# A change to a kernel

A Trainium2 kernel in raw Bass. Each change is traced through the code before it is run; then its result is given, and at the end why.

## The inputs

From the reference program:

~~~python
kernel_name = 'mk_pixart_seq_d1_seqx_r2_87c654'
~~~

The reference program's inputs, by name, type and shape:

~~~text
x: float32 [16, 224, 512]
cond_1024: float32 [16, 512]
ctx_1024: float32 [16, 750, 512]
L0_xcond_W_mod: float32 [512, 3072]
L0_xcond_b_mod: float32 [3072]
L0_xcond_W_qkv: float32 [512, 1536]
L0_xcond_b_qkv: float32 [1536]
L0_xcond_W_proj: float32 [512, 512]
L0_xcond_b_proj: float32 [512]
L0_xcond_W_qc: float32 [512, 512]
L0_xcond_b_qc: float32 [512]
L0_xcond_W_kvc: float32 [512, 1024]
L0_xcond_b_kvc: float32 [1024]
L0_xcond_W_cproj: float32 [512, 512]
L0_xcond_b_cproj: float32 [512]
L0_xcond_W_mlp1: float32 [512, 2048]
L0_xcond_b_mlp1: float32 [2048]
L0_xcond_W_mlp2: float32 [2048, 512]
L0_xcond_b_mlp2: float32 [512]
~~~

## The kernel

This version passes the check below. Parts that the changes do not touch are left out, as marked.

~~~python
from contextlib import ExitStack
import concourse.bass as bass
from concourse import mybir
ALU = mybir.AluOpType
ACT = mybir.ActivationFunctionType
F32 = mybir.dt.float32
F32R = mybir.dt.float32r
AX_X = mybir.AxisListType.X
P = 128
B, N, H = 16, 224, 512
S = 750
NH, HD = 16, 32
MLP = 4 * H
KC = H // P
HPG = P // HD
QT, QN = 2, N // 2
ST, SN = 6, S // 6
SHALF = (376, S - 376)
TERMS = 3
# ... lines 20 to 22 left out
class Batch:
    def __init__(self, c, i=0):
        self.c, self.i = c, i
        self.par = c % 2
    def plus(self, d):
        return Batch(self.c + d, self.i)
    def index(self):
        return self.i * 2 + self.c
    def n(self, per, k):
        return self.i * (2 * per) + (self.c * per + k)
    def pair(self, per, k=0):
        return self.i * per + ((self.c // 2) * per + k)
def wait(eng, sem, value):
    if not (isinstance(value, int) and value <= 0):
        eng.wait_ge(sem, value)
# ... lines 38 to 41 left out
def alloc(nc, ctx, phase):
    def sb(name, shape, dt=F32):
        return ctx.enter_context(nc.sbuf_tensor(f"{phase}_{name}", shape, dt))
    def ps(name, shape=(P, 512)):
        return ctx.enter_context(nc.psum_tensor(f"{phase}_{name}", list(shape), F32))
# ... lines 47 to 54 left out
    return sb, ps, sem
def constants_phase(nc, ident, select, neg_half, eps):
    with ExitStack() as ctx:
        sb, ps, sem = alloc(nc, ctx, "constants")
# ... lines 59 to 75 left out
def condition_phase(nc, cond_t, w_mod, b_mod, gates, mod_t, ident):
    NM = 6 * H
    with ExitStack() as ctx:
        sb, ps, sem = alloc(nc, ctx, "condition")
# ... lines 80 to 94 left out
        ORDER = [SHIFT_A, SCALE_A, SHIFT_M, SCALE_M, GATE_A, GATE_M]
# ... lines 96 to 107 left out
        def _(act):
            act.wait_ge(cond_in, 16)
            act.activation(c_exp[:], c_in[:], ACT.Exp, scale=-1.0).then_inc(exp_done, 1)
        @block.vector
        def _(dve):
# ... lines 113 to 119 left out
            for n, m in enumerate(ORDER):
                dve.wait_ge(acc_done, n + 1)
                at = slice(m * H, (m + 1) * H)
# ... lines 123 to 129 left out
        def _(pe):
# ... lines 131 to 137 left out
            for n, m in enumerate((SHIFT_A, SCALE_A, SHIFT_M, SCALE_M)):
                for k in range(KC):
                    at = (n * KC + k) * B
                    last = pe.transpose(cols[:, at:at + B], rows[:, m * H + k * P:m * H + (k + 1) * P], ident[0:B, 0:B])
            last.then_inc(cols_done, 1)
def split_weights(nc, phase, parts):
    RING = 4
    with ExitStack() as ctx:
        sb, ps, sem = alloc(nc, ctx, f"{phase}_split")
# ... lines 147 to 175 left out
def load_columns(nc, phase, pairs):
    with ExitStack() as ctx:
        sb, ps, sem = alloc(nc, ctx, f"{phase}_columns")
# ... lines 179 to 185 left out
def self_phase(nc, x, w_qkv, b_qkv_t, w_proj, b_proj, w_qc, b_qc_t, gates, x1, qc, mod_t, ident, select, neg_half, eps):
    with ExitStack() as ctx:
        sb, ps, sem = alloc(nc, ctx, "self")
# ... lines 189 to 206 left out
        kst = sb("kst", [TERMS * HD, 2, HPG, KC, N], F32R)
        qst = sb("qst", [TERMS * HD, 2, HPG, KC, N], F32R)
        vt = sb("vt", [QN, 2, QT, H])
        pr = sb("pr", [QN, 2, QT, N])
        prT = sb("prT", [QN, HPG, QT, N])
        ou = sb("ou", [P, KC, N])
        nmax = sb("nmax", [QN, 2, QT])
# ... lines 214 to 224 left out
        sc_ps = [ps(f"sc_ps{i}") for i in range(2)]
        tr_ps = [ps(f"tr_ps{i}") for i in range(2)]
        pj_ps = [ps(f"pj_ps{i}") for i in range(2)]
# ... lines 228 to 235 left out
        v_ps, v_done = sem("v_ps"), sem("v_done")
        k_stacked = [sem(f"k_stacked{p}") for p in range(2)]
        q_stacked = [sem(f"q_stacked{p}") for p in range(2)]
        scored, maxed, exped, pT_ps, pT_done = (sem(s) for s in ("scored", "maxed", "exped", "pT_ps", "pT_done"))
        pv_done, inverted, rT_ps, rT_done, rb_ps, rb_done, o_done = (sem(s) for s in ("pv_done", "inverted", "rT_ps", "rT_done", "rb_ps", "rb_done", "o_done"))
# ... lines 241 to 257 left out
        def _(sp):
# ... lines 259 to 261 left out
            def stack(b, low_done, dst, sems, users):
                sp.wait_ge(low_done, b.n(2, 2))
                for j in range(HPG):
                    for r in range(TERMS):
                        sp.dma_start(dst[HD * r:HD * r + HD, b.par, j].bitcast(F32),
                                     nat[users[r]][HD * j:HD * j + HD].bitcast(F32)).then_inc(sems[b.par], 16)
# ... lines 268 to 302 left out
        def _(pe):
            def trans_x(b):
                pe.wait_ge(xhat1, b.n(1, 1))
                for c in range(2):
                    for k in range(2):
                        for t in range(QT):
                            at = k * N + t * QN
                            last = pe.transpose(pj_ps[c][:, at:at + QN], x_in[:, t, (2 * c + k) * P:(2 * c + k + 1) * P], ident[0:QN, 0:QN])
                    last.then_inc(xT_ps, 1)
            def channels(c, w, first_chunk, src, done):
                for m in range(2):
                    at = (first_chunk + m) * P
# ... lines 315 to 323 left out
            def score(b, h):
                if h == 0:
                    pe.wait_ge(k_stacked[b.par], b.pair(STACK, STACK))
                    pe.wait_ge(q_stacked[b.par], b.pair(STACK, STACK))
                wait(pe, exped, b.n(NH, h - 1))
                g, j = h // HPG, h % HPG
                for t in range(QT):
                    last = pe.matmul(sc_ps[h % 2][0:QN, t * N:(t + 1) * N], qst[:, b.par, j, g, t * QN:(t + 1) * QN],
                                     kst[:, b.par, j, g, :], start=True, stop=True)
                last.then_inc(scored, 1)
            def trans_p(b, h):
                pe.wait_ge(exped, b.n(NH, h + 1))
                wait(pe, pT_done, b.n(NH, h - 1))
                for kt in range(QT):
                    for t in range(QT):
                        at = kt * N + t * QN
                        last = pe.transpose(tr_ps[h % 2][0:QN, at:at + QN], pr[:, h % 2, t, kt * QN:(kt + 1) * QN], ident[0:QN, 0:QN])
                last.then_inc(pT_ps, 1)
            def pv(b, g):
                pe.wait_ge(pT_done, b.n(NH, HPG * g + HPG))
                if g == 0:
                    pe.wait_ge(v_done, b.n(2, 2))
                wait(pe, o_done, b.n(KC, g))
                for kt in range(QT):
                    for j in range(HPG):
                        ch = g * P + j * HD
                        last = pe.matmul(o_ps[HD * j:HD * j + HD, 0:N], vt[:, b.par, kt, ch:ch + HD], prT[:, j, kt],
                                         start=kt == 0, stop=kt == QT - 1)
                last.then_inc(pv_done, 1)
                pe.wait_ge(inverted, b.n(KC, g + 1))
                wait(pe, rb_done, b.n(KC, g))
                for t in range(QT):
                    last = pe.transpose(r_ps[0:HPG, t * QN:(t + 1) * QN], rinv[:, :, t], ident[0:QN, 0:QN])
                last.then_inc(rT_ps, 1)
            def spread(b, g):
                pe.wait_ge(rT_done, b.n(KC, g + 1))
                pe.matmul(r_ps[:, 0:N], select[:], rT[:], start=True, stop=True).then_inc(rb_ps, 1)
            def trans_y(b):
                pe.wait_ge(xhat2, b.n(1, 1))
                for c in range(2):
                    for k in range(2):
                        for t in range(QT):
                            at = k * N + t * QN
                            last = pe.transpose(pj_ps[c][:, at:at + QN], x_res[:, t, (2 * c + k) * P:(2 * c + k + 1) * P], ident[0:QN, 0:QN])
                    last.then_inc(yT_ps, 1)
            def body(b, att, nxt, prv):
                a, z = b.plus(1), b.plus(-1)
                for h in range(NH):
# ... lines 372 to 384 left out
                    if nxt and h == 2:
                        pe.wait_ge(v_done, b.n(2, 2))
# ... lines 387 to 391 left out
                    if prv and h in (5, 6):
                        if nxt:
                            pe.wait_ge(k_l, a.n(2, h - 4))
                        else:
                            pe.wait_ge(v_done, 2 * B)
# ... lines 397 to 414 left out
                    if nxt and h == 15:
                        for c in range(2):
# ... lines 417 to 420 left out
                            tokens(c, c, wqkv, 2 * H, xT, v_ps)
# ... lines 422 to 429 left out
            for c in range(2):
                pe.wait_ge(q_l, c + 1)
                tokens(c, c, wqkv, 2 * H, xT, v_ps)
            bodies(pe, body)
        @block.vector
        def _(dve):
# ... lines 436 to 448 left out
            def modulate(b):
                wait(dve, xT_l, b.n(1, 0))
                for c in range(2):
                    dve.wait_ge(xT_ps, b.n(2, c + 1))
                    for k in range(2):
                        m = 2 * c + k
                        last = dve.tensor_scalar(xv[:, m], pj_ps[c][:, k * N:(k + 1) * N], mod_t[:, KC + m, bass.ds(b.index(), 1)],
                                                 mod_t[:, m, bass.ds(b.index(), 1)], ALU.mult, ALU.add)
                last.then_inc(xT_v, 1)
            def lows(b, c, high, low, bias, first_chunk):
                dve.wait_ge(high, b.n(2, c + 1))
                for m in range(2):
                    last = dve.scalar_tensor_tensor(out=nat[1][:, 2 * c + m], in0=pj_ps[c][:, m * N:(m + 1) * N],
                                                    scalar=bias[:, first_chunk + m:first_chunk + m + 1],
                                                    in1=nat[0][:, 2 * c + m].bitcast(F32), op0=ALU.add, op1=ALU.subtract)
                last.then_inc(low, 1)
            def add_bias(b, t):
                dve.wait_ge(proj_ps, b.n(2, t + 1))
                wait(dve, x1_out, b.n(32, 0))
                dve.tensor_tensor(y[:, t], pj_ps[t][0:QN, :], bproj[:], ALU.add).then_inc(proj_done, 1)
# ... lines 469 to 473 left out
            def low_y(b):
                for c in range(2):
                    dve.wait_ge(yT_h, b.n(2, c + 1))
                    dve.tensor_tensor(yT[1][:, 2 * c:2 * c + 2], pj_ps[c][:, 0:2 * N].rearrange("p (m n) -> p m n", m=2),
                                      yT[0][:, 2 * c:2 * c + 2].bitcast(F32), ALU.subtract).then_inc(yT_l, 1)
            def row_max(b, h):
                dve.wait_ge(scored, b.n(NH, h + 1))
                wait(dve, exped, b.n(NH, h - 1))
                dve.tensor_reduce(nmax[:, h % 2], sc_ps[h % 2][0:QN, 0:QT * N].rearrange("p (t k) -> p t k", t=QT), AX_X, ALU.max,
                                  negate=True).then_inc(maxed, 1)
            def copy_p(b, h):
                dve.wait_ge(pT_ps, b.n(NH, h + 1))
                if h % HPG == 0:
                    wait(dve, pv_done, b.n(KC, h // HPG))
                dve.tensor_copy(prT[:, h % HPG], tr_ps[h % 2][0:QN, 0:QT * N].rearrange("p (k t) -> p k t", k=QT)).then_inc(pT_done, 1)
            def invert(b, g):
                dve.wait_ge(exped, b.n(NH, HPG * g + HPG))
                wait(dve, rT_ps, b.n(KC, g))
                dve.reciprocal(rinv[:], rsum[:, g % 2]).then_inc(inverted, 1)
            def normalize(b, g):
                dve.wait_ge(rb_done, b.n(KC, g + 1))
                dve.wait_ge(pv_done, b.n(KC, g + 1))
# ... lines 496 to 498 left out
            def body(b, att, nxt, prv):
                a, z = b.plus(1), b.plus(-1)
                for h in range(NH):
                    if att:
                        row_max(b, h)
                    if h > 0 and att:
                        copy_p(b, h - 1)
                    if h == 0 and prv:
                        copy_p(z, NH - 1)
                        invert(z, KC - 1)
                    if h % HPG == 0 and h > 0 and att:
                        invert(b, h // HPG - 1)
# ... lines 511 to 549 left out
        def _(act):
            def apply_ln(b, src, dst, rs, nm, s_nmr, s_out):
                act.wait_ge(s_nmr, b.n(1, 1))
                for t in range(QT):
                    last = act.activation(dst[:, t], src[:, t], ACT.Identity, bias=nm[:, t:t + 1], scale=rs[:, t:t + 1])
                last.then_inc(s_out, 1)
            def high_x(b):
                act.wait_ge(xT_v, b.n(1, 1))
                wait(act, v_ps, b.n(2, 0))
                act.copy(xT[0][:], xv[:]).then_inc(xT_h, 1)
            def highs(b, c, ready, high, bias, first_chunk):
                act.wait_ge(ready, b.n(2, c + 1))
                for m in range(2):
                    last = act.activation(nat[0][:, 2 * c + m], pj_ps[c][:, m * N:(m + 1) * N], ACT.Identity,
                                          bias=bias[:, first_chunk + m:first_chunk + m + 1])
                last.then_inc(high, 1)
            def copy_v(b, t):
                act.wait_ge(v_ps, b.n(2, t + 1))
                wait(act, pv_done, b.n(KC, -KC))
                act.copy(vt[:, b.par, t], pj_ps[t][0:QN, :]).then_inc(v_done, 1)
            def exps(b, h):
                act.wait_ge(maxed, b.n(NH, h + 1))
                wait(act, pT_ps, b.n(NH, h - 1))
                if h % HPG == 0:
                    wait(act, inverted, b.n(KC, h // HPG - 1))
                for t in range(QT):
                    last = act.activation(pr[:, h % 2, t], sc_ps[h % 2][0:QN, t * N:(t + 1) * N], ACT.Exp,
                                          bias=nmax[:, h % 2, t:t + 1], accum_out=rsum[:, (h // HPG) % 2, h % HPG, t:t + 1])
                last.then_inc(exped, 1)
            def copy_rT(b, g):
                act.wait_ge(rT_ps, b.n(KC, g + 1))
                wait(act, rb_ps, b.n(KC, g))
                act.copy(rT[:], r_ps[0:HPG, 0:N]).then_inc(rT_done, 1)
            def copy_rb(b, g):
                act.wait_ge(rb_ps, b.n(KC, g + 1))
                wait(act, o_done, b.n(KC, g))
                act.copy(rb[:], r_ps[:, 0:N]).then_inc(rb_done, 1)
            def highs_o(b):
                wait(act, c_ps, b.n(2, 0))
                for g in range(KC):
                    act.wait_ge(o_done, b.n(KC, g + 1))
                    act.activation(yT[0][:, g], ou[:, g], ACT.Identity, bias=bqkv[:, 2 * KC + g:2 * KC + g + 1]).then_inc(oT_h, 1)
            def highs_y(b):
                act.wait_ge(proj_ps, b.n(2, 2))
                for c in range(2):
                    act.wait_ge(yT_ps, b.n(2, c + 1))
                    act.copy(yT[0][:, 2 * c:2 * c + 2], pj_ps[c][:, 0:2 * N].rearrange("p (m n) -> p m n", m=2)).then_inc(yT_h, 1)
            def body(b, att, nxt, prv):
                a, z = b.plus(1), b.plus(-1)
                for h in range(NH):
                    if att:
                        exps(b, h)
                    if h == 0 and prv:
                        copy_rT(z, KC - 1)
                    if h % HPG == 0 and h > 0 and att:
                        copy_rT(b, h // HPG - 1)
                    if h == 1 and prv:
                        copy_rb(z, KC - 1)
                    if h % HPG == 1 and h > 1 and att:
                        copy_rb(b, h // HPG - 1)
# ... lines 610 to 615 left out
                    if nxt and h in (4, 5):
                        if h == 4:
                            act.wait_ge(q_stacked[b.par], b.pair(STACK, STACK))
                            wait(act, qc_out, z.n(32, 0))
                        highs(a, h - 4, k_ps, k_h, bqkv, KC + 2 * (h - 4))
                    if nxt and h in (9, 10):
                        if h == 9:
                            act.wait_ge(k_stacked[a.par], a.pair(STACK, STACK))
# ... lines 624 to 628 left out
                    if prv and h in (14, 15):
                        if nxt and h == 14:
                            act.wait_ge(q_stacked[a.par], a.pair(STACK, STACK))
# ... lines 632 to 680 left out
def cross_phase(nc, ctx_in_dram, w_kvc, b_kvc_t, qc, o_dram, ident, select, neg_half, eps):
    with ExitStack() as ctx:
        sb, ps, sem = alloc(nc, ctx, "cross")
# ... lines 684 to 687 left out
        kst = sb("kst", [TERMS * HD, KC, HPG, S], F32R)
        qst = sb("qst", [TERMS * HD, KC, HPG, N], F32R)
        nat = [sb(f"nat_{s}", [P, 2, S], F32R) for s in "hl"]
        cT = [sb(f"cT_{s}", [P, KC, S], F32R) for s in "hl"]
        vt = sb("vt", [SN, 2, ST, H])
        c_in = sb("c_in", [SN, ST, H])
        pr = sb("pr", [QN, 2, QT, S])
        prT = sb("prT", [SN, HPG, ST, N])
        ou = sb("ou", [P, 2, N])
        nmax = sb("nmax", [QN, 2, QT])
        rsum = sb("rsum", [QN, 2, HPG, QT])
        rinv = sb("rinv", [QN, HPG, QT])
        rT = sb("rT", [HPG, N])
        rb = sb("rb", [P, N])
        st = sb("st", [SN, ST, 6])
# ... lines 703 to 713 stand in the diff
        k_ps, k_h, k_l = sem("k_ps"), sem("k_h"), sem("k_l")
        v_ps, v_done = sem("v_ps"), sem("v_done")
        k_stacked = [sem(f"k_stacked{g}") for g in range(KC)]
        q_stacked = [sem(f"q_stacked{g}") for g in range(KC)]
        scored_t = [sem(f"scored_t{t}") for t in range(QT)]
        maxed, exped, pT_ps = sem("maxed"), sem("exped"), sem("pT_ps")
        pT_dve, pT_act = sem("pT_dve"), sem("pT_act")
        pv_done, inverted, rT_ps, rT_done, rb_ps, rb_done, o_done = (sem(s) for s in ("pv_done", "inverted", "rT_ps", "rT_done", "rb_ps", "rb_done", "o_done"))
        o_out = [sem(f"o_out{i}") for i in range(2)]
# ... lines 723 to 732 stand in the diff
            body(Batch(1), True, True, True)
            with eng.Fori(0, (B - 4) // 2) as i:
                body(Batch(2, i), True, True, True)
                body(Batch(3, i), True, True, True)
            body(Batch(B - 2), True, True, True)
            body(Batch(B - 1), True, False, True)
            body(Batch(B), False, False, True)
        def bank_free(eng, b, fill):
            at = ORDER.index(fill)
            if at == 0:
                wait(eng, v_done, b.n(ST, 0))
                return
            kind, *where = ORDER[at - 1]
            if kind == "c":
                eng.wait_ge(cT_l, b.n(ST, where[0] + 1))
            elif kind == "k":
                eng.wait_ge(k_l, b.n(2 * KC, 2 * where[0] + where[1] + 1))
            else:
                eng.wait_ge(v_done, b.n(ST, where[0] + 1))
# ... lines 752 to 754 left out
        def _(sp):
            def load_c(b):
                wait(sp, cT_ps, b.n(ST, 0))
                sp.dma_start(c_in[:], ctx_in_dram[bass.ds(b.index(), 1)].rearrange("a (t p) n -> p (a t) n", p=SN)).then_inc(c_loaded, 16)
            def load_q(b, g):
                wait(sp, scored_t[QT - 1], b.n(NH, HPG * (g + 1) - NH))
                for r, s in enumerate((0, 0, 1)):
                    src = qc[bass.ds(b.index(), 1), s, g * P:(g + 1) * P].rearrange("a (j d) t -> d (a j) t", d=HD)
                    sp.dma_start(qst[HD * r:HD * r + HD, g].bitcast(F32), src).then_inc(q_stacked[g], 16)
            def stack_k(b, g):
                sp.wait_ge(k_l, b.n(2 * KC, 2 * g + 2))
                wait(sp, scored_t[QT - 1], b.n(NH, HPG * (g + 1) - NH))
                for j in range(HPG):
                    for r, s in enumerate((0, 1, 0)):
                        sp.dma_start(kst[HD * r:HD * r + HD, g, j].bitcast(F32),
# ... lines 770 to 786 left out
        def _(pe):
            def fill_(b, fill):
                bank_free(pe, b, fill)
                kind, *where = fill
                if kind == "c":
                    t, = where
                    pe.wait_ge(chat, b.n(2, t // 3 + 1))
                    for k in range(KC):
                        last = pe.transpose(pj_ps[:, k * SN:(k + 1) * SN], c_in[:, t, k * P:(k + 1) * P], ident[0:SN, 0:SN])
                    last.then_inc(cT_ps, 1)
                elif kind == "k":
                    g, half = where
                    pe.wait_ge(cT_l, b.n(ST, ST))
                    c0, cn = HALVES[half]
                    for k in range(KC):
                        last = product(pe, pj_ps[:, 0:cn], tuple(w[:, k, g * P:(g + 1) * P] for w in wkv),
                                       tuple(c[:, k, c0:c0 + cn] for c in cT), k == 0, k == KC - 1)
                    last.then_inc(k_ps, 1)
                else:
                    t, = where
                    pe.wait_ge(cT_l, b.n(ST, ST))
                    for k in range(KC):
                        last = product(pe, pj_ps[0:SN, :], tuple(c[:, k, t * SN:(t + 1) * SN] for c in cT),
                                       tuple(w[:, k, H:2 * H] for w in wkv), k == 0, k == KC - 1)
                    last.then_inc(v_ps, 1)
            def score(b, h):
                g, j = h // HPG, h % HPG
                if j == 0:
                    pe.wait_ge(k_stacked[g], b.n(STACK, STACK))
# ... lines 816 to 847 stand in the diff
                for kt in range(ST):
                    for j in range(HPG):
                        ch = g * P + j * HD
                        last = pe.matmul(or_ps[HD * j:HD * j + HD, 0:N], vt[:, b.par, kt, ch:ch + HD], prT[:, j, kt],
                                         start=kt == 0, stop=kt == ST - 1)
                last.then_inc(pv_done, 1)
                pe.wait_ge(inverted, b.n(KC, g + 1))
                for t in range(QT):
                    last = pe.transpose(or_ps[0:HPG, R0 + t * QN:R0 + (t + 1) * QN], rinv[:, :, t], ident[0:QN, 0:QN])
                last.then_inc(rT_ps, 1)
            def spread(b, g):
                pe.wait_ge(rT_done, b.n(KC, g + 1))
                pe.matmul(or_ps[:, R0:R0 + N], select[:], rT[:], start=True, stop=True).then_inc(rb_ps, 1)
# ... lines 861 to 886 stand in the diff
            def stats(b, half):
                if half == 0:
                    dve.wait_ge(c_loaded, b.n(16, 16))
                at = range(3 * half, 3 * half + 3)
                for t in at:
                    last = dve.bn_stats(st[:, t], c_in[:, t])
                last.then_inc(stats_done, 1)
                dve.wait_ge(stats_done, b.n(2, half + 1))
                dve.memset(turn[:], 0.0)
                for t in at:
                    last = dve.bn_aggr(mv[:, t], st[:, t])
                last.then_inc(mvs, 1)
            def neg_mean(b, half):
                dve.wait_ge(rstd, b.n(2, half + 1))
                at = slice(3 * half, 3 * half + 3)
                dve.scalar_tensor_tensor(out=nm[:, at], in0=mv[:, at, 0], scalar=-1.0, in1=rs[:, at], op0=ALU.mult, op1=ALU.mult).then_inc(nmr, 1)
            def low(b, fill):
                kind, *where = fill
                if kind == "c":
                    t, = where
                    dve.wait_ge(cT_h, b.n(ST, t + 1))
                    at = slice(t * SN, (t + 1) * SN)
                    dve.tensor_tensor(cT[1][:, :, at], pj_ps[:, 0:KC * SN].rearrange("p (k n) -> p k n", k=KC),
                                      cT[0][:, :, at].bitcast(F32), ALU.subtract).then_inc(cT_l, 1)
                if kind == "k":
                    g, half = where
                    c0, cn = HALVES[half]
# ... lines 914 to 930 stand in the diff
                dve.reciprocal(rinv[:], rsum[:, g % 2]).then_inc(inverted, 1)
            def normalize(b, g):
                dve.wait_ge(rb_done, b.n(KC, g + 1))
                wait(dve, o_out[g % 2], b.n(32, 16 * (g // 2)))
                dve.tensor_tensor(ou[:, g % 2], or_ps[:, 0:N], rb[:], ALU.mult).then_inc(o_done, 1)
# ... lines 936 to 957 stand in the diff
                    if far(b) and h in (9, 12):
                        neg_mean(b.plus(2), 0 if h == 9 else 1)
            for half in range(2):
                stats(Batch(0), half)
                neg_mean(Batch(0), half)
            for f in ORDER:
                low(Batch(0), f)
# ... lines 965 to 970 stand in the diff
            def apply_ln(b, half):
                act.wait_ge(nmr, b.n(2, half + 1))
                for t in range(3 * half, 3 * half + 3):
                    last = act.activation(c_in[:, t], c_in[:, t], ACT.Identity, bias=nm[:, t:t + 1], scale=rs[:, t:t + 1])
                last.then_inc(chat, 1)
            def high(b, fill):
                kind, *where = fill
                if kind == "c":
                    t, = where
                    act.wait_ge(cT_ps, b.n(ST, t + 1))
                    if t == 0:
                        wait(act, v_ps, b.n(ST, 0))
                        wait(act, k_ps, b.n(2 * KC, 0))
                    act.copy(cT[0][:, :, t * SN:(t + 1) * SN], pj_ps[:, 0:KC * SN].rearrange("p (k n) -> p k n", k=KC)).then_inc(cT_h, 1)
                elif kind == "k":
                    g, half = where
                    c0, cn = HALVES[half]
                    act.wait_ge(k_ps, b.n(2 * KC, 2 * g + half + 1))
                    if half == 0:
                        if g >= 2:
                            act.wait_ge(k_stacked[g - 2], b.n(STACK, STACK))
# ... lines 992 to 1016 stand in the diff
                act.copy(rT[:], or_ps[0:HPG, R0:R0 + N]).then_inc(rT_done, 1)
            def copy_rb(b, g):
                act.wait_ge(rb_ps, b.n(KC, g + 1))
                wait(act, o_done, b.n(KC, g))
                act.copy(rb[:], or_ps[:, R0:R0 + N]).then_inc(rb_done, 1)
# ... lines 1022 to 1045 stand in the diff
                apply_ln(Batch(0), half)
            for f in ORDER:
# ... lines 1048 to 1053 stand in the diff
            def inverse_std(b, half):
                at = slice(3 * half, 3 * half + 3)
                pool.wait_ge(mvs, b.n(2, half + 1))
                pool.tensor_tensor(ve[:, at], mv[:, at, 1], eps[0:SN, 0:3], ALU.add).then_inc(vareps, 1)
                pool.wait_ge(vareps, b.n(2, half + 1))
                pool.tensor_tensor(rs[:, at], ve[:, at], neg_half[0:SN, 0:3], ALU.pow).then_inc(rstd, 1)
            def store(b, g):
# ... lines 1061 to 1082 left out
def mlp_phase(nc, x1, o_dram, b_vc_t, w_cproj, b_cproj, w_mlp1, b_mlp1_t, w_mlp2, b_mlp2, gates, out, mod_t, ident, neg_half, eps):
# ... lines 1084 to 1086 left out
    with ExitStack() as ctx:
        sb, ps, sem = alloc(nc, ctx, "mlp")
# ... lines 1089 to 1110 left out
        h_ps = [ps(f"h_ps{i}") for i in range(2)]
        a_ps = [ps(f"a_ps{i}") for i in range(2)]
        c_ps = [ps(f"c_ps{i}") for i in range(2)]
        t_ps = [ps(f"t_ps{i}") for i in range(2)]
# ... lines 1115 to 1153 left out
        def _(pe):
# ... lines 1155 to 1161 left out
            def trans_x(b):
                pe.wait_ge(xhat, b.n(1, 1))
                wait(pe, xT_v, b.n(1, 0))
                for c in range(2):
                    for k in range(2):
                        for t in range(QT):
                            at = k * N + t * QN
                            last = pe.transpose(t_ps[c][:, at:at + QN], x_in[:, t, (2 * c + k) * P:(2 * c + k + 1) * P], ident[0:QN, 0:QN])
                    last.then_inc(xT_ps, 1)
            def hidden(b, p):
# ... lines 1172 to 1174 left out
                for m in range(2):
                    at = (2 * p + m) * P
                    for k in range(KC):
                        last = product(pe, h_ps[p % 2][:, m * N:(m + 1) * N], tuple(w[:, k, at:at + P] for w in w1),
# ... lines 1179 to 1208 left out
        def _(dve):
# ... lines 1210 to 1214 left out
            def residual(b, t):
                dve.wait_ge(cp_ps, b.n(2, t + 1))
                wait(dve, summed, b.n(2, -2))
                dve.tensor_tensor(x2[:, b.par, t], c_ps[t][0:QN, :], bcp[:], ALU.add).then_inc(cp_done, 1)
            def stats(b):
                for t in range(QT):
                    dve.wait_ge(x2_done, b.n(2, t + 1))
                    last = dve.bn_stats(st[:, t], x2[:, b.par, t])
# ... lines 1223 to 1277 left out
        def _(act):
            def high_o(b):
                act.wait_ge(o_loaded, b.n(16, 16))
                wait(act, cp_ps, b.n(2, 0))
                for g in range(KC):
                    act.activation(oT[0][:, g], o_in[:, g], ACT.Identity, bias=bv[:, g:g + 1]).then_inc(oT_h, 1)
            def apply_ln(b):
                act.wait_ge(nmr, b.n(1, 1))
                for t in range(QT):
                    last = act.activation(x_in[:, t], x2[:, b.par, t], ACT.Identity, bias=nm[:, t:t + 1], scale=rs[:, t:t + 1])
                last.then_inc(xhat, 1)
            def high_x(b):
                act.wait_ge(xT_v, b.n(1, 1))
                wait(act, h_mm, b.n(PAIRS, 0))
                act.copy(xT[0][:], xv[:]).then_inc(xT_h, 1)
            def gelu(b, p):
                act.wait_ge(h_mm, b.n(PAIRS, p + 1))
                wait(act, h_l, b.n(PAIRS, p - 1))
                for m in range(2):
                    c = 2 * p + m
                    last = act.activation(hv[:, p % 2, m], h_ps[p % 2][:, m * N:(m + 1) * N], ACT.Gelu_apprx_tanh, bias=b1[:, c:c + 1])
# ... lines 1299 to 1316 left out
        def _(pool):
            def add_x1(b, t):
# ... lines 1319 to 1321 left out
                pool.tensor_tensor(x2[:, b.par, t], x2[:, b.par, t], x_in[:, t], ALU.add).then_inc(x2_done, 1)
# ... lines 1323 to 1330 left out
            def gated_sum(b, t):
# ... lines 1332 to 1336 left out
                pool.tensor_tensor(y[:, t], y[:, t], x2[:, b.par, t], ALU.add).then_inc(summed, 1)
# ... lines 1338 to 1350 left out
def build(nc, x, context, cond_t, w_mod, b_mod, w_qkv, b_qkv_t, w_proj, b_proj, w_qc, b_qc_t, w_kvc, b_kvc_t,
          w_cproj, b_cproj, w_mlp1, b_mlp1_t, w_mlp2, b_mlp2, out):
    x1 = nc.dram_tensor("x1", (B, N, H), F32, kind="Internal").ap()
    qc = nc.dram_tensor("qc", (B, 2, H, N), F32, kind="Internal").ap()
    o_cross = nc.dram_tensor("o_cross", (B, H, N), F32, kind="Internal").ap()
    gates = nc.dram_tensor("gates", (2, B, H), F32, kind="Internal").ap()
    with ExitStack() as ctx:
        sb, ps, sem = alloc(nc, ctx, "shared")
        ident = sb("ident", [P, P])
# ... lines 1360 to 1362 left out
        constants_phase(nc, ident, select, neg_half, eps)
        condition_phase(nc, cond_t, w_mod, b_mod, gates, mod_t, ident)
        self_phase(nc, x, w_qkv, b_qkv_t, w_proj, b_proj, w_qc, b_qc_t, gates, x1, qc, mod_t[:, 0:2 * KC], ident, select, neg_half, eps)
        cross_phase(nc, context, w_kvc, b_kvc_t, qc, o_cross, ident, select, neg_half, eps)
        mlp_phase(nc, x1, o_cross, b_kvc_t[:, KC:2 * KC], w_cproj, b_cproj, w_mlp1, b_mlp1_t, w_mlp2, b_mlp2, gates, out,
                  mod_t[:, 2 * KC:4 * KC], ident, neg_half, eps)
# ... lines 1369 to 1389 left out
~~~

## The check

Each version is built for the chip and then run in the instruction-level simulator with its race detector on. The run must end, and the outputs must be finite and agree with the reference within bounds. A version can fail by a data race, a semaphore race, a deadlock, NaN or inf, wrong values, a read of memory that it has not written, or a refusal by the build. The simulator fills memory that was never written with NaN and refuses most reads of bytes that still belong to an earlier tile.

## Change 1, to the kernel above

~~~diff
--- before.py
+++ after.py
@@ -703,11 +703,12 @@
         turn = sb("turn", [1, 1])
         mv = sb("mv", [SN, ST, 2])
         ve, rs, nm = sb("ve", [SN, ST]), sb("rs", [SN, ST]), sb("nm", [SN, ST])
-        sc_ps = [ps(f"sc_ps{i}", (P, 1024)) for i in range(2)]
-        tr_ps = [ps(f"tr_ps{i}") for i in range(2)]
+        sc_ps = ps("sc_ps", (P, 3 * 512))
+        tr_ps = [ps(f"tr_ps{i}") for i in range(ST // 2)]
         pj_ps = ps("pj_ps")
         or_ps = ps("or_ps")
-        SC0 = 512 - SHALF[0]
+        SC0 = (0, 3 * 512 - S)
+        CUT = ((0, 512, S), (0, S - 512, S))
         R0 = 256
         c_loaded, stats_done, mvs, vareps, rstd, nmr, chat = (sem(s) for s in ("c_loaded", "stats_done", "mvs", "vareps", "rstd", "nmr", "chat"))
         cT_ps, cT_h, cT_l = sem("cT_ps"), sem("cT_h"), sem("cT_l")
@@ -723,10 +724,9 @@
         STACK, QSTACK = 16 * HPG * TERMS, 16 * TERMS
         HALVES = ((0, SHALF[0]), (SHALF[0], SHALF[1]))
         FILL = [[("c", 0), ("c", 1)], [("c", 2), ("c", 3)], [("c", 4), ("c", 5)], [("v", 0)],
-                [("k", 0, 0)], [("k", 0, 1)], [("v", 1)], [("k", 1, 0)], [("k", 1, 1)], [("k", 2, 0), ("v", 2)],
-                [("k", 2, 1)], [("v", 3)], [("k", 3, 0)], [("k", 3, 1)], [("v", 4)], [("v", 5)]]
+                [("k", 0, 0)], [("k", 0, 1)], [("v", 1)], [("k", 1, 0)], [("k", 1, 1)], [("k", 2, 0)],
+                [("k", 2, 1), ("v", 2)], [("v", 3)], [("k", 3, 0)], [("k", 3, 1)], [("v", 4)], [("v", 5)]]
         ORDER = [f for step in FILL for f in step]
-        BY_ACT = 1
         block = ctx.enter_context(nc.Block())
         def bodies(eng, body):
             body(Batch(0), True, True, False)
@@ -816,32 +816,26 @@
                     pe.wait_ge(q_stacked[g], b.n(QSTACK, QSTACK))
                 for t in range(QT):
                     wait(pe, exped, b.n(NH * QT, h * QT + t - 1))
-                    for c0, cn in HALVES:
-                        last = pe.matmul(sc_ps[t][0:QN, SC0 + c0:SC0 + c0 + cn], qst[:, g, j, t * QN:(t + 1) * QN],
-                                         kst[:, g, j, c0:c0 + cn], start=True, stop=True)
+                    for c0, c1 in zip(CUT[t], CUT[t][1:]):
+                        last = pe.matmul(sc_ps[0:QN, SC0[t] + c0:SC0[t] + c1], qst[:, g, j, t * QN:(t + 1) * QN],
+                                         kst[:, g, j, c0:c1], start=True, stop=True)
                     last.then_inc(scored_t[t], 1)
             def trans_p(b, h):
+                pe.wait_ge(exped, b.n(NH * QT, (h + 1) * QT))
                 for c in range(ST // 2):
-                    u = h * (ST // 2) + c
                     if c == 0:
-                        pe.wait_ge(exped, b.n(NH * QT, (h + 1) * QT))
-                    free_bank(b, u)
+                        wait(pe, pT_dve, b.n(NH, h))
+                    else:
+                        wait(pe, pT_act, b.n(2 * NH, 2 * h - 2 + c))
                     for m in range(2):
                         for t in range(QT):
                             at = m * N + t * QN
                             kt = 2 * c + m
-                            last = pe.transpose(tr_ps[u % 2][0:SN, at:at + QN], pr[:, h % 2, t, kt * SN:(kt + 1) * SN], ident[0:QN, 0:QN])
+                            last = pe.transpose(tr_ps[c][0:SN, at:at + QN], pr[:, h % 2, t, kt * SN:(kt + 1) * SN], ident[0:QN, 0:QN])
                     last.then_inc(pT_ps, 1)
-            def free_bank(b, u):
-                w = u - 2
-                h, c = (w // 3, w % 3)
-                if c == BY_ACT:
-                    wait(pe, pT_act, b.n(NH, h + 1))
-                else:
-                    wait(pe, pT_dve, b.n(2 * NH, 2 * h + (1 if c == 0 else 2)))
             def pv(b, g):
-                pe.wait_ge(pT_dve, b.n(2 * NH, 2 * HPG * (g + 1)))
-                pe.wait_ge(pT_act, b.n(NH, HPG * (g + 1)))
+                pe.wait_ge(pT_dve, b.n(NH, HPG * (g + 1)))
+                pe.wait_ge(pT_act, b.n(2 * NH, 2 * HPG * (g + 1)))
                 if g == 0:
                     pe.wait_ge(v_done, b.n(ST, ST))
                 wait(pe, o_done, b.n(KC, g))
@@ -861,26 +855,29 @@
             def body(b, att, nxt, prv):
                 a, z = b.plus(1), b.plus(-1)
                 for h in range(NH):
-                    if att:
-                        score(b, h)
                     if nxt:
                         fill_(a, FILL[h][0])
+                    if h == 1 and prv:
+                        pv(z, KC - 1)
+                    if h % HPG == 1 and h > 1 and att:
+                        pv(b, h // HPG - 1)
                     if h > 0 and att:
                         trans_p(b, h - 1)
                     if h == 0 and prv:
                         trans_p(z, NH - 1)
+                    if h == 2 and prv:
+                        spread(z, KC - 1)
+                    if h % HPG == 2 and h > 2 and att:
+                        spread(b, h // HPG - 1)
+                    if h < NH - 1 and att:
+                        score(b, h + 1)
+                    if h == NH - 1 and nxt:
+                        score(a, 0)
                     if nxt and len(FILL[h]) > 1:
                         fill_(a, FILL[h][1])
-                    if h == 0 and prv:
-                        pv(z, KC - 1)
-                    if h % HPG == 0 and h > 0 and att:
-                        pv(b, h // HPG - 1)
-                    if h == 1 and prv:
-                        spread(z, KC - 1)
-                    if h % HPG == 1 and h > 1 and att:
-                        spread(b, h // HPG - 1)
             for f in ORDER:
                 fill_(Batch(0), f)
+            score(Batch(0), 0)
             bodies(pe, body)
         @block.vector
         def _(dve):
@@ -914,17 +911,20 @@
                     dve.wait_ge(k_h, b.n(2 * KC, 2 * g + half + 1))
                     dve.scalar_tensor_tensor(out=nat[1][:, g % 2, c0:c0 + cn], in0=pj_ps[:, 0:cn], scalar=bkv[:, g:g + 1],
                                              in1=nat[0][:, g % 2, c0:c0 + cn].bitcast(F32), op0=ALU.add, op1=ALU.subtract).then_inc(k_l, 1)
-            def row_max(b, h):
-                for t in range(QT):
-                    dve.wait_ge(scored_t[t], b.n(NH, h + 1))
-                    wait(dve, exped, b.n(NH * QT, (h - 2) * QT + t + 1))
-                    dve.tensor_reduce(nmax[:, h % 2, t:t + 1], sc_ps[t][0:QN, SC0:SC0 + S], AX_X, ALU.max, negate=True).then_inc(maxed, 1)
+                if kind == "v":
+                    t, = where
+                    dve.wait_ge(v_ps, b.n(ST, t + 1))
+                    wait(dve, pv_done, b.n(KC, -KC))
+                    dve.tensor_copy(vt[:, b.par, t], pj_ps[0:SN, :]).then_inc(v_done, 1)
+            def row_max(b, h, t):
+                dve.wait_ge(scored_t[t], b.n(NH, h + 1))
+                wait(dve, exped, b.n(NH * QT, (h - 2) * QT + t + 1))
+                dve.tensor_reduce(nmax[:, h % 2, t:t + 1], sc_ps[0:QN, SC0[t]:SC0[t] + S], AX_X, ALU.max, negate=True).then_inc(maxed, 1)
             def copy_p(b, h):
-                for c in (0, 2):
-                    dve.wait_ge(pT_ps, b.n(3 * NH, 3 * h + c + 1))
-                    if h % HPG == 0 and c == 0:
-                        wait(dve, pv_done, b.n(KC, h // HPG))
-                    dve.tensor_copy(prT[:, h % HPG, 2 * c:2 * c + 2], tr_ps[(3 * h + c) % 2][0:SN, 0:2 * N].rearrange("p (k t) -> p k t", k=2)).then_inc(pT_dve, 1)
+                dve.wait_ge(pT_ps, b.n(3 * NH, 3 * h + 1))
+                if h % HPG == 0:
+                    wait(dve, pv_done, b.n(KC, h // HPG))
+                dve.tensor_copy(prT[:, h % HPG, 0:2], tr_ps[0][0:SN, 0:2 * N].rearrange("p (k t) -> p k t", k=2)).then_inc(pT_dve, 1)
             def invert(b, g):
                 dve.wait_ge(exped, b.n(NH * QT, HPG * QT * (g + 1)))
                 wait(dve, rT_ps, b.n(KC, g))
@@ -936,22 +936,26 @@
             def body(b, att, nxt, prv):
                 a, z = b.plus(1), b.plus(-1)
                 for h in range(NH):
-                    if att:
-                        row_max(b, h)
+                    if h == 0 and prv:
+                        invert(z, KC - 1)
+                    if h % HPG == 0 and h > 0 and att:
+                        invert(b, h // HPG - 1)
                     if nxt:
                         low(a, FILL[h][0])
                     if h > 0 and att:
                         copy_p(b, h - 1)
                     if h == 0 and prv:
                         copy_p(z, NH - 1)
-                        invert(z, KC - 1)
-                    if h % HPG == 0 and h > 0 and att:
-                        invert(b, h // HPG - 1)
+                    for t in range(QT):
+                        if h < NH - 1 and att:
+                            row_max(b, h + 1, t)
+                        if h == NH - 1 and nxt:
+                            row_max(a, 0, t)
                     if nxt and len(FILL[h]) > 1:
                         low(a, FILL[h][1])
-                    if h == 2 and prv:
+                    if h == 3 and prv:
                         normalize(z, KC - 1)
-                    if h % HPG == 2 and h > 2 and att:
+                    if h % HPG == 3 and h > 3 and att:
                         normalize(b, h // HPG - 1)
                     if far(b) and h in (8, 11):
                         stats(b.plus(2), 0 if h == 8 else 1)
@@ -965,6 +969,8 @@
             for half in range(2):
                 stats(Batch(1), half)
                 neg_mean(Batch(1), half)
+            for t in range(QT):
+                row_max(Batch(0), 0, t)
             bodies(dve, body)
         @block.scalar
         def _(act):
@@ -992,25 +998,20 @@
                         else:
                             wait(act, k_stacked[g + 2], b.n(STACK, 0))
                     act.activation(nat[0][:, g % 2, c0:c0 + cn], pj_ps[:, 0:cn], ACT.Identity, bias=bkv[:, g:g + 1]).then_inc(k_h, 1)
-                else:
-                    t, = where
-                    act.wait_ge(v_ps, b.n(ST, t + 1))
-                    wait(act, pv_done, b.n(KC, -KC))
-                    act.copy(vt[:, b.par, t], pj_ps[0:SN, :]).then_inc(v_done, 1)
             def exps(b, h):
                 wait(act, pT_ps, b.n(3 * NH, 3 * (h - 1)))
                 if h % HPG == 0:
                     wait(act, inverted, b.n(KC, h // HPG - 1))
                 for t in range(QT):
                     act.wait_ge(maxed, b.n(NH * QT, h * QT + t + 1))
-                    act.activation(pr[:, h % 2, t], sc_ps[t][0:QN, SC0:SC0 + S], ACT.Exp, bias=nmax[:, h % 2, t:t + 1],
+                    act.activation(pr[:, h % 2, t], sc_ps[0:QN, SC0[t]:SC0[t] + S], ACT.Exp, bias=nmax[:, h % 2, t:t + 1],
                                    accum_out=rsum[:, (h // HPG) % 2, h % HPG, t:t + 1]).then_inc(exped, 1)
             def copy_p(b, h):
-                c = BY_ACT
-                act.wait_ge(pT_ps, b.n(3 * NH, 3 * h + c + 1))
-                if h % HPG == 0:
-                    wait(act, pv_done, b.n(KC, h // HPG))
-                act.copy(prT[:, h % HPG, 2 * c:2 * c + 2], tr_ps[(3 * h + c) % 2][0:SN, 0:2 * N].rearrange("p (k t) -> p k t", k=2)).then_inc(pT_act, 1)
+                for c in (1, 2):
+                    act.wait_ge(pT_ps, b.n(3 * NH, 3 * h + c + 1))
+                    if h % HPG == 0 and c == 1:
+                        wait(act, pv_done, b.n(KC, h // HPG))
+                    act.copy(prT[:, h % HPG, 2 * c:2 * c + 2], tr_ps[c][0:SN, 0:2 * N].rearrange("p (k t) -> p k t", k=2)).then_inc(pT_act, 1)
             def copy_rT(b, g):
                 act.wait_ge(rT_ps, b.n(KC, g + 1))
                 wait(act, rb_ps, b.n(KC, g))
@@ -1022,24 +1023,26 @@
             def body(b, att, nxt, prv):
                 a, z = b.plus(1), b.plus(-1)
                 for h in range(NH):
-                    if att:
-                        exps(b, h)
                     if nxt:
                         high(a, FILL[h][0])
                     if h > 0 and att:
                         copy_p(b, h - 1)
                     if h == 0 and prv:
                         copy_p(z, NH - 1)
+                    if h == 1 and prv:
+                        copy_rT(z, KC - 1)
+                    if h % HPG == 1 and h > 1 and att:
+                        copy_rT(b, h // HPG - 1)
+                    if h == 2 and prv:
+                        copy_rb(z, KC - 1)
+                    if h % HPG == 2 and h > 2 and att:
+                        copy_rb(b, h // HPG - 1)
+                    if h < NH - 1 and att:
+                        exps(b, h + 1)
+                    if h == NH - 1 and nxt:
+                        exps(a, 0)
                     if nxt and len(FILL[h]) > 1:
                         high(a, FILL[h][1])
-                    if h == 0 and prv:
-                        copy_rT(z, KC - 1)
-                    if h % HPG == 0 and h > 0 and att:
-                        copy_rT(b, h // HPG - 1)
-                    if h == 1 and prv:
-                        copy_rb(z, KC - 1)
-                    if h % HPG == 1 and h > 1 and att:
-                        copy_rb(b, h // HPG - 1)
                     if far(b) and h in (10, 13):
                         apply_ln(b.plus(2), 0 if h == 10 else 1)
             for half in range(2):
@@ -1048,6 +1051,7 @@
                 high(Batch(0), f)
             for half in range(2):
                 apply_ln(Batch(1), half)
+            exps(Batch(0), 0)
             bodies(act, body)
         @block.gpsimd
         def _(pool):
~~~

### Trace

1. The diff, hunk by hunk.
- Tensors: `sc_ps` becomes one `(P, 1536)` tensor, `tr_ps` becomes three banks, `SC0 = (0, 786)`, and `CUT` is added.
- `FILL`: `("v", 2)` moves from step 9 to step 10; `BY_ACT` goes.
- PE `score`, `trans_p`, `pv`: new columns, one `tr_ps` bank per c, `free_bank` removed, and the `pT_dve` and `pT_act` rates exchanged.
- PE `body`: `score` runs one head ahead; `pv` and `spread` move one step later; `score(Batch(0), 0)` is added up front.
- DVE: evacuates v into `vt`; `row_max` takes t; `copy_p` takes c = 0 only; `invert`, `row_max` and `normalize` move.
- ACT: v evacuation removed; `copy_p` takes c = 1, 2; `exps` runs one head ahead; `copy_rT` and `copy_rb` move one step later.

2. Space and legality. PSUM before: 2 x 2 + 2 + 1 + 1 = 8 banks. After: 3 + 3 + 1 + 1 = 8 banks, so it fits. `sc_ps` is 6144 bytes per partition. Matmul outputs at t=0 are columns 0-511 (bank 0) and 512-749 (bank 1). At t=1, 786 + 238 = 1024, so they are 786-1023 (bank 1) and 1024-1535 (bank 2). No matmul crosses a bank and none exceeds 512 columns. The piece widths 512 and 238 are even. Moving v to DVE reads PSUM and writes SBUF, which VectorE may do. No new operand looks illegal.

3. Transpose counts. `trans_p(b, h)` at c=0 waits `pT_dve` >= h; `copy_p` on DVE gives one per head. At c=1 it waits 2h-1, which is head h-1's first ACT copy; at c=2 it waits 2h, the second. For h=0 these are 0, -1 and 0 relative to the batch, so they name the previous batch's last copies. `pv(b, g)` waits 4(g+1) and 8(g+1), matching 1 and 2 per head. `v_done` still gets six per batch, now all from DVE. These close.

4. Could the shifted order deadlock? Take h=5. PE `pv(b, 0)` needs `pT_dve` for heads 0-3 (DVE steps 1-4) and `inverted` 1 (DVE step 4). It stands before `trans_p(b, 4)`. DVE `copy_p(b, 4)` then waits `pv_done` >= 1, already incremented by an earlier PE instruction. ACT `copy_rT(b, 0)` follows its `copy_p(b, 4)`, which needs only PE's `trans_p` of the same step. At h=6 `spread` needs that `rT_done`; at h=7 `normalize` needs `rb_done`. At h=9 `pv(b, 1)` needs `o_done` 1, from DVE step 7. No cycle.

5. First and last trips. `score(Batch(0), 0)`, `row_max(Batch(0), 0, t)` and `exps(Batch(0), 0)` precede the bodies on all three engines. Body step 0 asks for head 1, step 14 for head 15, step 15 for head 0 of `a` when `nxt`. In body(B-1), `nxt` is False and nothing extra is scored. In body(B), h=0..3 finish group 3: `trans_p`/`invert`, `pv`/`copy_rT`, `spread`/`copy_rb`, `normalize`. The SP body that issues `load_q` and `stack_k` is left out; the printed waits on `scored_t` are reached no later than before.

6. Buffer reuse one head ahead. `exps(b, h+1)` writes `pr[(h+1)%2]` and waits `pT_ps` >= 3h, so transposes through head h-1 have completed. `rsum` parity: group G waits `inverted` >= G-1, which covers group G-2. `nmax` reuse waits `exped` for head h-2 at the same t. `vt[:, b.par, t]` is written after `pv_done` n(KC, -KC), all of batch b-2. These close.

7. The `pj_ps` chain. After v, the next `bank_free` waits `v_done`, now incremented by DVE's copy. At step 10, `("k", 2, 1)` is freed by `k_l` from DVE's first `low`, before `("v", 2)`; PE asks for it after `score(b, 11)`, and DVE reaches `low` for v after `row_max(b, 11, t)`. ACT `high` for "v" now does nothing. Order holds.

8. The `or_ps` bank. `copy_rT` reads it after `rT_ps`, PE next writes after `rT_done`, `copy_rb` reads after `rb_ps`, `normalize` after `rb_done`, and the next `pv` after `o_done`. One engine at a time.

9. Does `sc_ps` keep one engine at a time per bank? Bytes first: 0-749 and 786-1535 are disjoint, so no element is shared. Bank 1, however, holds 512-749 of t=0 and 786-1023 of t=1, on the same partitions 0-111. The Trainium skill's PSUM page says two different engines on one bank and quadrant at once raise `PSUM_COLLISION`, even at disjoint columns, reads against reads included; guarding goes by bank, not address.

10. Test PE against ACT, for head 2. `score(b, 2)` at t=0 waits `exped` >= 2*2+0-1 = 3 relative to the batch: `exps(b, 1)` at t=0 has finished. `exps(b, 1)` at t=1 is the fourth increment and may be reading 786-1535, bank 1 included. PE then writes 512-749 in bank 1. PE's other waits before it in step 1 include `trans_p(b, 0)`, which waits `exped` >= 2, and `pv(z, KC-1)`, which concerns earlier heads. None requires 4. Nothing orders the pair.

11. Test PE against DVE, same head. After its t=0 matmuls PE increments `scored_t[0]`, and `row_max(b, 2, 0)` may start on columns 0-749. `score` at t=1 waits only `exped` >= 4, head 1's last exponent, and writes 786-1023 in bank 1. No wait on `maxed` exists in `score`. Nothing orders this pair either.

12. Test DVE against ACT. `row_max(b, 2, 0)` raises `maxed` to 5, which lets `exps(b, 2)` at t=0 read banks 0 and 1. DVE goes on to `row_max(b, 2, 1)` after `scored_t[1]`, reading banks 1 and 2, with its `exped` wait at (2-2)*2+1+1 = 2. Both read bank 1 with no order. Even the first head shows it: `score(Batch(0), 0)` waits on no positive `exped`, so t=1's bank 1 write may meet `row_max(Batch(0), 0, 0)`. Before the change t=0 and t=1 had separate two-bank tensors, so these same waits sufficed.

13. Weighing. Counts, deadlock, space and element-level hazards close on the printed lines. The single fault is the shared middle bank of `sc_ps`, with three unordered pairs recurring on every head. The earliest is in the first score of batch 0, PE at t=1 against DVE's maximum of t=0. Values might survive where the bank rule is not modelled, which is the remaining path to a pass. The forecast is a PSUM bank conflict reported as a data race.

Verdict before the run: it fails with a data race (chance of passing: 24 in 100).

### Result

The version failed with a data race.

~~~text
PsumBankConflict: PSUM bank conflict (core 0): DVE READ(cross_sc_ps) and the earlier PE WRITE(cross_sc_ps) both use PSUM bank 1, partitions 0-31, and nothing orders them: the earlier instruction is PE instruction #5803 and engine DVE is only synchronized with PE instructions through #5802.
Prior Instruction I-6733 :  PE Matmult out=[dt.float32@cross_sc_ps_set+786:[[1536, 112], [1, 238]]] in=[dt.float32r@cross_kst_set:[[12000, 96], [1, 238]], dt.float32r@cross_qst_set+112:[[3584, 96], [1, 112]]] start_tensor_calc=True stop_tensor_calc=True tile_size=(128, 128) tile_position=(0, 0) 
Current Instruction I-11221 : DVE TensorReduce wait:S[cross_scored_t0]>=1 out=[dt.float32@cross_nmax_set:[[4, 112], [1, 1]]] in=[dt.float32@cross_sc_ps_set:[[1536, 112], [1, 750]]] op=AluOpType.max axis=AxisListType.X negate=True  update:S[cross_maxed]++1
~~~

## Trying a fix

Step 12 found this pair: PE #5803, the t=1 write at 786, meets DVE's t=0 maximum over 0-749 in bank 1, ordered only through #5802. Steps 10 and 11 name its siblings. `score` must wait for every prior user of bank 1; one `exped` count covers all three.

~~~diff
--- before.py
+++ after.py
@@ -816,5 +816,5 @@
                     pe.wait_ge(q_stacked[g], b.n(QSTACK, QSTACK))
                 for t in range(QT):
-                    wait(pe, exped, b.n(NH * QT, h * QT + t - 1))
+                    wait(pe, exped, b.n(NH * QT, h * QT + t))
                     for c0, c1 in zip(CUT[t], CUT[t][1:]):
                         last = pe.matmul(sc_ps[0:QN, SC0[t] + c0:SC0[t] + c1], qst[:, g, j, t * QN:(t + 1) * QN],
~~~

At t=0 PE now waits for head h-1's t=1 exponent; at t=1 it waits for head h's t=0 exponent, hence its maximum too. `scored_t[1]` then holds DVE's t=1 read behind ACT's t=0 read. The new risk is a deadlock, since PE waits on ACT inside one `score`; the t=0 chain needs only earlier PE work. Counts and space stay unchanged. Left-out SP and Pool code, or a hidden second fault, remains. Chance of passing: 88 in 100.

The patched version passed the check.

The pass confirms that the added order clears the reported conflict and brings no deadlock; the patched version was not run on a chip. It cures the fault and keeps the three-bank packing. It gives up t=1's scores overlapping the same head's t=0 maximum and exponent, even for bank 2. Step 11 gives the reported pair's general form; the DVE/ACT sibling is in step 12. "needs only earlier PE work" omits Pool's `rstd`, awaited by `neg_mean(Batch(1), half)` before the first maximum.

## Why change 1 failed

The deciding rule, on the Trainium skill's PSUM page, is bank by quadrant, disjoint columns included. Before the change each t had its own two-bank tensor, so the previous head's exponent of the same t was order enough. That page measured `PSUM_COLLISION` and wrong reads for such overlaps, so on a chip the run would end with that error, and could read wrong values, when the two coincide. This kernel was not run there.

The trace in hindsight. Step 12 decided it, naming the reported pair at the first head; steps 9 and 11 give the bank rule and the general form.

Step 10 is false in its example when `nxt` holds: "None requires 4. Nothing orders the pair". PE's step 1 `fill_` of ("c", 2) waits `cT_l` for ("c", 1). That follows ACT's `high` of ("c", 1), queued after both parts of `exps(b, 1)`. An open PE/ACT pair is `score(b, 5)` at t=0 against `exps(b, 4)` at t=1. Step 13's "recurring on every head" is therefore too wide.

Step 4's "needs only PE's `trans_p` of the same step" omits `pv_done` >= 1, which `copy_p(b, 4)` also waits for; it is already met.

Step 5 rested partly on the left-out SP body; the patched version ran to its end with that body. The first result settles that the checker models the bank rule.

To carry over. When separate PSUM tensors are packed into one, check which 2 KiB bank each part touches, and require an order between engines for every shared bank and quadrant even where the columns are disjoint. Waits that sufficed for private banks do not carry over.
